# A change to a kernel

A Trainium2 kernel in Tile for eight cores. Each change is traced through the code before it is run; then its result is given, and at the end why.

## The inputs

From the reference program:

~~~python
kernel_name = 'mk_perceiver_d1_seqx_r8_d2a0ea'
~~~

The reference program's inputs, by name, type and shape, before any split over the cores:

~~~text
x: bfloat16 [128, 32, 128]
ctx_768: bfloat16 [128, 257, 96]
L0_xattn_Wq: bfloat16 [128, 1024]
L0_xattn_Wk: bfloat16 [96, 1024]
L0_xattn_Wv: bfloat16 [96, 1024]
L0_xattn_Wo: bfloat16 [1024, 128]
L0_xattn_bo: bfloat16 [128]
L0_attn_mix_k: bfloat16 [1, 1, 128]
L0_attn_mix_v: bfloat16 [1, 1, 128]
L0_attn_mix_r: bfloat16 [1, 1, 128]
L0_attn_W_key: bfloat16 [128, 128]
L0_attn_W_value: bfloat16 [128, 128]
L0_attn_W_receptance: bfloat16 [128, 128]
L0_attn_W_output: bfloat16 [128, 128]
L0_attn_time_decay: bfloat16 [16]
L0_attn_time_first: bfloat16 [16]
L0_ffn_Wr: bfloat16 [8, 128]
L0_ffn_br: bfloat16 [8]
L0_ffn_W1: bfloat16 [8, 512, 128]
L0_ffn_b1: bfloat16 [8, 512]
L0_ffn_W2: bfloat16 [8, 128, 512]
L0_ffn_b2: bfloat16 [8, 128]
~~~

## The kernel

This version passes the check below.

~~~python
from contextlib import nullcontext
from concourse import mybir
from concourse.masks import make_identity
dt = mybir.dt
F = mybir.ActivationFunctionType
A = mybir.AluOpType
AX = mybir.AxisListType
BF, FP = dt.bfloat16, dt.float32
G = 2
NB = 8
RAW = 2
SLOW = False
URG = 13
def input_shard_spec():
    ax = ("core_a", "core_b", "hbm")
    return {"x": (ax, None, None), "ctx_768": (ax, None, None)}
class K:
    pass
def load(nc, ins, cp):
    k = K()
    V, S, T, P, D = nc.vector, nc.scalar, nc.tensor, nc.gpsimd, nc.sync
    def c(shape, d, name):
        return cp.tile(shape, d, name=name)
    k.c = c
    k.x = c([128, G, 2, 128], BF, "x_in")
    k.wkT = c([128, 8, 96], BF, "wkT")
    k.wqT = c([128, 8, 128], BF, "wqT")
    k.wvT = c([128, 8, 96], BF, "wvT")
    k.ctxA = c([128, 16, 2, 128], BF, "ctxA")
    k.ctx = c([128, 16, 2, 96], BF, "ctx")
    k.cl = c([16, 96], BF, "cl")
    k.clw = c([1, RAW, 96], BF, "clw")
    k.clb = c([128, 16, 96], BF, "clb")
    k.wo = c([128, 8, 128], BF, "wo")
    k.bo_b = c([128, 128], BF, "bo_b")
    k.rwn = c([128, 4, 128], BF, "rwn")
    k.sm = c([48, 128], BF, "sm")
    k.td = c([1, 2, 16], BF, "td")
    k.wr = c([8, 129], BF, "wr")
    k.b2 = c([8, 128], BF, "b2")
    k.w1n = c([128, 32, 128], BF, "w1n")
    def ctx_load(eng, lo, hi):
        eng.dma_start(out=k.ctx[:, lo:hi].rearrange("p b j e -> p b (j e)"),
                      in_=ins["ctx_768"][lo:hi, 0:256, :].rearrange("b (p j) e -> p b (j e)", j=2))
    D.dma_start_transpose(k.wkT[:], ins["L0_xattn_Wk"][:, :])
    S.dma_start(out=k.x[:].rearrange("p a i c -> p a (i c)"),
                in_=ins["x"][:, :, :].flatten().rearrange("(a p ic) -> p a ic", a=G, p=128))
    S.dma_start(out=k.cl[:], in_=ins["ctx_768"][:, 256, :])
    D.dma_start_transpose(k.wqT[:], ins["L0_xattn_Wq"][:, :])
    for j in range(2):
        S.dma_start(out=k.ctxA[:, 0:RAW, j, 0:96],
                    in_=ins["ctx_768"][0:RAW, 0:256, :].rearrange("b (p j) e -> p b j e", j=2)[:, :, j])
    S.dma_start(out=k.clw[:], in_=ins["ctx_768"][0:RAW, 256, :].unsqueeze(0))
    D.dma_start(out=k.clb[:, RAW:], in_=ins["ctx_768"][RAW:, 256, :].partition_broadcast(128))
    ctx_load(D, RAW, 4)
    ctx_load(D, 4, 8)
    D.dma_start_transpose(k.wvT[:], ins["L0_xattn_Wv"][:, :])
    D.dma_start(out=k.wo[:], in_=ins["L0_xattn_Wo"][:, :].rearrange("(j p) c -> p j c", p=128))
    ctx_load(D, 8, 16)
    for n, w in enumerate(("W_key", "W_value", "W_receptance", "W_output")):
        D.dma_start(out=k.rwn[:, n, :], in_=ins["L0_attn_" + w][:, :])
    S.preload_act_table_set("natural_log_exp_and_others")
    return k
def load_small(nc, k, ins):
    P = nc.gpsimd
    for n, w in enumerate(("mix_k", "mix_v", "mix_r")):
        P.dma_start(out=k.sm[n:n + 1, :], in_=ins["L0_attn_" + w][0, :, :])
    P.dma_start(out=k.sm[3:35, :], in_=ins["L0_ffn_b1"][:, :].rearrange("e (c f) -> (e c) f", f=128))
    P.dma_start(out=k.td[:, 0, :], in_=ins["L0_attn_time_decay"][:].unsqueeze(0))
    P.dma_start(out=k.td[:, 1, :], in_=ins["L0_attn_time_first"][:].unsqueeze(0))
    P.dma_start(out=k.bo_b[:], in_=ins["L0_xattn_bo"][:].partition_broadcast(128))
def load_w1(nc, k, ins):
    P = nc.gpsimd
    for q in range(4):
        P.dma_start(out=k.w1n[:, 8 * q:8 * q + 8, :],
                    in_=ins["L0_ffn_W1"][2 * q:2 * q + 2, :, :].rearrange("e (c f) d -> f (e c) d", f=128))
    P.dma_start(out=k.wr[:, 0:128], in_=ins["L0_ffn_Wr"][:, :])
    P.dma_start(out=k.wr[:, 128:129], in_=ins["L0_ffn_br"][:].unsqueeze(1))
    P.dma_start(out=k.b2[:], in_=ins["L0_ffn_b2"][:, :])
def setup(nc, k, ps):
    c = k.c
    V, S, T, P, D = nc.vector, nc.scalar, nc.tensor, nc.gpsimd, nc.sync
    wz = c([128, 512], BF, "wz")
    V.memset(wz[:], 0.0)
    warm = ps.tile([128, 512], FP, name="warm", tag="psO", bufs=2)
    for _ in range(16):
        T.matmul(warm[:], lhsT=wz[:, 0:128], rhs=wz[:], start=True, stop=True)
    k.ident = c([128, 128], BF, "ident")
    make_identity(nc, k.ident[:])
    k.identf = c([128, 128], FP, "identf")
    P.tensor_copy(k.identf[:], k.ident[:])
    k.eps = c([128, 1], FP, "eps")
    V.memset(k.eps[:], 1e-5)
    V.memset(k.ctxA[:, :, :, 97:128], 0.0)
    V.memset(k.ctxA[:, :, :, 96:97], 1.0)
    k.ones = c([128, 128], BF, "ones")
    V.memset(k.ones[:], 0.0)
    V.memset(k.ones[0:1, :], 1.0)
    k.ln20 = c([128, 1], FP, "ln20")
    V.memset(k.ln20[:], -13.862943611198906)
    k.onec = c([128, 1], BF, "onec")
    V.memset(k.onec[:], 1.0)
    k.clr = c([128, RAW, 97], BF, "clr")
    V.memset(k.clr[:], 0.0)
    V.memset(k.clr[0:1, :, 96:97], 1.0)
    k.ctxT = c([128, 16, 2, 128], BF, "ctxT")
    k.M = c([128, 16, 128], BF, "M")
    V.memset(k.M[:, :, 96:128], 0.0)
    k.clT = c([128, 16], FP, "clT")
    k.clZ = c([128, 16], BF, "clZ")
    V.memset(k.clT[:], 0.0)
    V.memset(k.clZ[:], 0.0)
    k.os = [c([128, 2, 4, 128], BF, f"os{n}") for n in range(3)]
    for t in k.os:
        V.memset(t[:, :, :, 96:128], 0.0)
    k.VO = c([128, 16, 128], BF, "VO")
    V.memset(k.VO[96:128], 0.0)
    k.VOs = c([128, 128], BF, "VOs")
    V.memset(k.VOs[96:128, :], 0.0)
    k.q = [c([128, 16, 2, 128], BF, f"q{g}") for g in range(G)]
    k.OT = [c([128, NB, 512], BF, f"OT{g}") for g in range(G)]
    k.hs = [c([128, 4, 256], BF, f"hs{n}") for n in range(3)]
    k.xbo = c([128, G, 2, 128], FP, "xbo")
    k.rwT = c([128, 4, 128], BF, "rwT")
    k.woT = k.rwT[:, 3, :]
    k.w1m = c([128, 32, 128], BF, "w1m")
    k.w1T = c([128, 32, 128], BF, "w1T")
    k.w2T = c([128, 4, 1024], BF, "w2T")
    k.xn3 = [c([128, 2, 128], FP, f"xn3_{g}") for g in range(G)]
    k.x2T = [c([128, NB, 33], BF, f"x2T{g}") for g in range(G)]
    k.ekp = [c([128, NB, 33], FP, f"ekp{g}") for g in range(G)]
    k.ebp = [c([128, NB, 33], FP, f"ebp{g}") for g in range(G)]
    for g in range(G):
        for t in (k.x2T[g], k.ekp[g], k.ebp[g]):
            V.memset(t[:, :, 0:1], 0.0)
        V.memset(k.xn3[g][:, :, 0:1], 1.0)
def cl_prep(nc, k, ps):
    pc = ps.tile([96, 16], BF, name="pc", tag="mm", bufs=2)
    nc.tensor.transpose(pc[:], k.cl[:], k.ident[0:16, 0:16])
    nc.vector.tensor_copy(k.clT[0:96, :], pc[:])
    nc.vector.tensor_copy(k.clZ[0:96, RAW:], pc[:, RAW:])
def ctx_raw(nc, k, ps, lo, hi):
    for lo in range(lo, hi, 2):
        pt = ps.tile([128, 2, 2, 128], BF, name="pct", tag="mm", bufs=2)
        for b in range(2):
            for j in range(2):
                nc.tensor.transpose(pt[:, b, j, :], k.ctxA[:, lo + b, j, :], k.ident[:])
        for b in range(2):
            nc.vector.tensor_scalar(k.ctxT[:, lo + b], pt[:, b], k.clT[:, lo + b:lo + b + 1], None, A.subtract)
def ctx_sub(nc, k, lo, hi):
    nc.gpsimd.tensor_tensor(k.ctxA[:, lo:hi, :, 0:96], k.ctx[:, lo:hi],
                            k.clb[:, lo:hi].unsqueeze(2).to_broadcast([128, hi - lo, 2, 96]), A.subtract)
def ctx_tr(nc, k, lo, hi):
    nc.sync.dma_start_transpose(k.ctxT[:, lo:hi].rearrange("e b j p -> e (b j) p"),
                                k.ctxA[:, lo:hi].rearrange("p b j e -> p (b j e)"))
def fold_q(nc, k, ps):
    for t in range(2):
        pm = ps.tile([128, 2, 512], FP, name="pm", tag="S", bufs=2)
        for a in range(2):
            for q in range(4):
                h = 2 * (4 * a + q) + t
                nc.tensor.matmul(pm[:, a, 96 * q:96 * q + 96], lhsT=k.wqT[64 * t:64 * t + 64, h // 2, :],
                                 rhs=k.wkT[64 * t:64 * t + 64, h // 2, :], start=True, stop=True)
        dst = k.M[:, :, 0:96].rearrange("p (a q t) e -> p t a q e", a=2, t=2)[:, t]
        src = pm[:, :, 0:384].rearrange("p a (q e) -> p a q e", e=96)
        for a in range(2):
            if t:
                nc.scalar.activation(dst[:, a], src[:, a], F.Copy, scale=0.125)
            else:
                nc.vector.tensor_scalar(dst[:, a], src[:, a], 0.125, None, A.mult)
def fold_v(nc, k, ps):
    for j in range(4):
        pm = ps.tile([96, 4, 128], FP, name="pvo", tag="mm", bufs=2)
        for q in range(4):
            h = 2 * (4 * (j // 2) + q) + j % 2
            r0 = 64 * (h % 2)
            nc.tensor.matmul(pm[:, q, :], lhsT=k.wvT[r0:r0 + 64, h // 2, :], rhs=k.wo[r0:r0 + 64, h // 2, :],
                             start=True, stop=True)
        dst = k.VO[0:96].rearrange("p (a q t) e -> p a t q e", a=2, t=2)[:, j // 2, j % 2]
        if j == 2:
            nc.vector.tensor_copy(dst, pm[:])
        else:
            nc.scalar.activation(dst, pm[:], F.Copy)
        yield
    pm = ps.tile([96, 128], FP, name="pvs", tag="mm", bufs=2)
    for j in range(8):
        nc.tensor.matmul(pm[:], lhsT=k.wvT[:, j, :], rhs=k.wo[:, j, :], start=(j == 0), stop=(j == 7))
    nc.vector.tensor_copy(k.VOs[0:96, :], pm[:])
    yield
def prep_rwkv(nc, k, ps):
    c = k.c
    V, S, T, P, D = nc.vector, nc.scalar, nc.tensor, nc.gpsimd, nc.sync
    tdr = c([1, 2, 16, 8], BF, "tdr")
    V.tensor_copy(tdr[:], k.td[:].unsqueeze(3).to_broadcast([1, 2, 16, 8]))
    one = c([1, 1], BF, "one")
    V.memset(one[:], 1.0)
    yield
    smT = ps.tile([128, 48], BF, name="smT", tag="mm", bufs=2)
    T.transpose(smT[:, 0:35], k.sm[0:35, :], k.ident[0:35, 0:35])
    ptd = ps.tile([128, 2], FP, name="ptd", tag="psO", bufs=2)
    for n in range(2):
        T.matmul(ptd[:, n:n + 1], lhsT=tdr[:, n, :, :].rearrange("o h e -> o (h e)"), rhs=one[:],
                 start=True, stop=True)
    yield
    k.cols = c([128, 35], FP, "cols")
    V.tensor_copy(k.cols[:], smT[:, 0:35])
    k.om = c([128, 3], FP, "om")
    V.tensor_scalar(k.om[:], k.cols[:, 0:3], -1.0, 1.0, A.mult, A.add)
    k.eu = c([128, 4], FP, "eu")
    S.activation(k.eu[:, 0:2], ptd[:], F.Exp)
    S.activation(k.eu[:, 2:3], k.eu[:, 0:1], F.Exp, scale=-1.0)
    yield
    yield
    k.wc = c([128, 3], FP, "wc")
    V.tensor_scalar(k.wc[:, 0:1], k.eu[:, 2:3], 1e-7, None, A.max)
    V.tensor_tensor(k.wc[:, 1:2], k.wc[:, 0:1], k.eu[:, 1:2], A.mult)
    V.tensor_scalar(k.wc[:, 2:3], k.wc[:, 0:1], 1e-6, None, A.mult)
    dec = c([128, 33], FP, "dec")
    V.tensor_scalar(dec[:], k.tio[:], k.eu[:, 0:1], 87.3, A.mult, A.is_le)
    V.tensor_scalar(dec[:], dec[:], k.wc[:, 0:1], None, A.mult)
    V.memset(dec[:, 0:1], 0.0)
    V.memset(dec[:, 32:33], 0.0)
    k.dec1 = dec
    yield
def pool_pre(nc, k):
    c, P = k.c, nc.gpsimd
    k.tio = c([128, 33], FP, "tio")
    P.iota(k.tio[:], [[1, 33]], base=0, channel_multiplier=0, allow_small_or_imprecise_dtypes=True)
    k.blk = c([128, 128], BF, "blk")
    P.memset(k.blk[:], 1.0)
    bv = k.blk[:].rearrange("p (h e) -> p h e", e=8)
    P.affine_select(out=bv, in_=bv, pattern=[[-8, 16], [0, 8]], compare_op=A.is_ge, fill=0.0, base=0,
                    channel_multiplier=1)
    P.affine_select(out=bv, in_=bv, pattern=[[8, 16], [0, 8]], compare_op=A.is_ge, fill=0.0, base=7,
                    channel_multiplier=-1)
    k.rank = c([128, 8], FP, "rk")
    P.iota(k.rank[:], [[-1, 8]], base=8, channel_multiplier=0, allow_small_or_imprecise_dtypes=True)
def pool_rwkv(nc, k):
    c, P = k.c, nc.gpsimd
    P.tensor_tensor(k.xbo[:].rearrange("p a i c -> p (a i) c"), k.x[:].rearrange("p a i c -> p (a i) c"),
                    k.bo_b[:].unsqueeze(1).to_broadcast([128, 2 * G, 128]), A.add)
    k.wA = c([128, 3, 128], BF, "wA")
    k.wB = c([128, 3, 128], BF, "wB")
    for w, m in ((k.wA, k.cols), (k.wB, k.om)):
        P.tensor_tensor(w[:], k.rwT[:, 0:3, :], m[:, 0:3].unsqueeze(2).to_broadcast([128, 3, 128]), A.mult)
    k.dec = c([128, NB, 33], FP, "dec8")
    P.tensor_copy(k.dec[:], k.dec1[:].unsqueeze(1).to_broadcast([128, NB, 33]))
def pool_w1(nc, k):
    c, P = k.c, nc.gpsimd
    k.wrm = c([8, 128], FP, "wrm")
    for q in range(4):
        sl = slice(8 * q, 8 * q + 8)
        P.tensor_tensor(k.w1m[:, sl, 1:128], k.w1n[:, sl, 1:128],
                        k.w1n[:, sl, 0:1].to_broadcast([128, 8, 127]), A.subtract)
        P.tensor_copy(k.w1m[:, sl, 0], k.cols[:, 3 + 8 * q:11 + 8 * q])
    P.tensor_tensor(k.wrm[:], k.wr[:, 0:128], k.wr[:, 0:1].to_broadcast([8, 128]), A.subtract)
    P.tensor_copy(k.wrm[:, 0:1], k.wr[:, 128:129])
def w1_tr(nc, k, q):
    sl = slice(8 * q, 8 * q + 8)
    nc.sync.dma_start_transpose(k.w1T[:, sl, :], k.w1m[:, sl, :].rearrange("f n d -> f (n d)"))
def w2_tr(nc, k, ins, q):
    nc.sync.dma_start_transpose(k.w2T[:, :, 256 * q:256 * q + 256],
                                ins["L0_ffn_W2"][2 * q:2 * q + 2, :, :].rearrange("e d f -> (e d) f"))
def prep_router(nc, k, ps):
    pw = ps.tile([128, 8], FP, name="pw", tag="mm", bufs=2)
    nc.tensor.transpose(pw[:], k.wrm[:], k.identf[0:8, 0:8])
    k.wrh = k.c([128, 8], BF, "wrh")
    k.wrl = k.c([128, 8], BF, "wrl")
    nc.vector.tensor_copy(k.wrh[:], pw[:])
    nc.vector.tensor_tensor(k.wrl[:], pw[:], k.wrh[:], A.subtract)
def behind(tc, later, earlier):
    tc.add_manual_dep(later.ins, earlier.ins.name, mybir.DependencyInfo(
        mybir.DependencyClass.NoSync, mybir.DependencyReason.DATA), reason="order")
def ln_stats(nc, k, wp, src):
    V, S = nc.vector, nc.scalar
    st = wp.tile([128, 2, 6], FP, name="st")
    mv = wp.tile([128, 2, 2], FP, name="mv")
    for i in range(2):
        V.bn_stats(st[:, i, :], src[:, i, :])
    for i in range(2):
        V.bn_aggr(mv[:, i, :], st[:, i, :])
    rs = wp.tile([128, 2, 2], FP, name="rs")
    S.activation(rs[:, :, 0], mv[:, :, 1], F.Ln, bias=k.eps[:])
    S.activation(rs[:, :, 1], rs[:, :, 0], F.Exp, scale=-0.5)
    return mv, rs
def ln_apply(nc, src, dst, mr, c0=0):
    mv, rs = mr
    for i in range(2):
        nc.vector.tensor_scalar(dst[:, i, c0:], src[:, i, c0:], mv[:, i, 0:1], rs[:, i, 1:2], A.subtract, A.mult)
def qproj(nc, k, g, wp, ps, first):
    V, S, T, P = nc.vector, nc.scalar, nc.tensor, nc.gpsimd
    mr = ln_stats(nc, k, wp, k.x[:, g])
    yield
    yield
    xn = wp.tile([128, 2, 128], BF, name="xn")
    ln_apply(nc, k.x[:, g], xn, mr)
    yield
    pt = ps.tile([128, 2, 128], BF, name="pt", tag="mm", bufs=2)
    for i in range(2):
        T.transpose(pt[:, i, :], xn[:, i, :], k.ident[:])
    yield
    xnT = wp.tile([128, 256], BF, name="xnT")
    V.tensor_copy(xnT[:], pt[:].rearrange("p i n -> p (i n)"))
    yield
    q = k.q[g]
    if first:
        plan = ((0, 4, "S", S), (4, 2, "mm", V), (6, 4, "S", S), (10, 2, "mm", V), (12, 2, "psO", V), (14, 2, "psO", S))
    else:
        plan = [(h, 2, "mm", (S, V)[h // 2 % 2]) for h in range(0, 16, 2)]
    for h, n, tag, eng in plan:
        pq = ps.tile([128, n, 256], FP, name="pq" + tag, tag=tag, bufs=2)
        for u in range(n):
            T.matmul(pq[:, u, :], lhsT=k.M[:, h + u, :], rhs=xnT[:], start=True, stop=True)
        yield
        dst = q[:, h:h + n].rearrange("e h i p -> e h (i p)")
        if eng is S:
            S.activation(dst, pq[:], F.Copy)
        else:
            V.tensor_copy(dst, pq[:])
        yield
class Attn:
    def __init__(self, nc, k, wp, ps, slow):
        self.nc, self.k, self.wp, self.ps, self.slow = nc, k, wp, ps, slow
        self.s, self.p, self.nm = {}, {}, {}
    def S(self, b):
        nc, k, wp, ps = self.nc, self.k, self.wp, self.ps
        V, S, T = nc.vector, nc.scalar, nc.tensor
        q = k.q[b // NB]
        bl = b % NB
        cs = slice(16 * bl, 16 * bl + 16)
        sT = self.s[b] = ps.tile([128, 2, 512], FP, name="sT", tag="S", bufs=2)
        if self.slow:
            nm = wp.tile([128, 4], FP, name="nm")
            nmb = self.nm[b] = wp.tile([128, 4], BF, name="nmb")
            qb = wp.tile([128, 16, 2, 16], BF, name="qb")
            V.tensor_copy(qb[:], q[:, :, :, cs])
            qf = qb[:].rearrange("e h i p -> e (h i p)")
            for t in range(4):
                sn = ps.tile([128, 256], FP, name="sn", tag="mm", bufs=2)
                T.matmul(sn[:], lhsT=qf[:, 128 * t:128 * t + 128],
                         rhs=k.ctxT[:, b].rearrange("e j p -> e (j p)"), start=True, stop=True)
                V.tensor_reduce(nm[:, t:t + 1], sn[:], AX.X, A.max)
            V.tensor_scalar(nmb[:], nm[:], 0.0, -1.0, A.max, A.mult)
        for j in range(2):
            T.matmul(sT[:, j, :], lhsT=k.ctxT[:, b, j, :], rhs=q[:, :, :, cs], start=True, stop=not self.slow)
            if self.slow:
                for t in range(4):
                    T.matmul(sT[:, j, 128 * t:128 * t + 128], lhsT=nmb[:, t:t + 1].to_broadcast([128, 128]),
                             rhs=k.ident[:], start=False, stop=(t == 3))
    def E(self, b):
        pT = self.p[b] = self.wp.tile([128, 2, 512], BF, name="pT")
        self.nc.scalar.activation(pT[:], self.s[b][:], F.Exp)
    def O(self, b):
        nc, k, wp, ps = self.nc, self.k, self.wp, self.ps
        V, S, T = nc.vector, nc.scalar, nc.tensor
        raw, pT = b < RAW, self.p[b]
        o = self.o = ps.tile([128, 4, 97], FP, name="o", tag="psO", bufs=2)
        if self.slow:
            nmb = self.nm[b]
            el = ps.tile([1, 4, 128], FP, name="el", tag="mm", bufs=2)
            for t in range(4):
                T.matmul(el[:, t, :], lhsT=nmb[:, t:t + 1], rhs=k.ident[:], start=True, stop=True)
            er = wp.tile([1, 4, 128], BF, name="er")
            S.activation(er[:], el[:], F.Exp)
            self.last = wp.tile([128, 4], FP, name="last")
            S.activation(self.last[:], nmb[:], F.Exp)
        if raw:
            if self.slow:
                for t in range(4):
                    T.matmul(o[:, t, :], lhsT=er[:, t, :], rhs=k.clr[0:1, b, :], start=(t == 0), stop=False,
                             skip_group_check=True)
            else:
                T.matmul(o[:], lhsT=k.ones[:], rhs=k.clr[:, b, :].unsqueeze(1).to_broadcast([128, 4, 97]),
                         start=True, stop=False, skip_group_check=True)
        elif not self.slow:
            T.matmul(o[:, :, 96], lhsT=k.ones[:], rhs=k.ones[:, 0:4], start=True, stop=False, skip_group_check=True)
        for t in range(4):
            for j in range(2):
                T.matmul(o[:, t, :], lhsT=pT[:, j, 128 * t:128 * t + 128], rhs=k.ctxA[:, b, j, 0:97],
                         start=(self.slow and not raw and t == 0 and j == 0), stop=(j == 1), skip_group_check=True)
    def N1(self, b):
        k, o = self.k, self.o
        V = self.nc.vector
        r = k.r[:, b, :]
        if self.slow and b >= RAW:
            V.tensor_tensor(r, o[:, :, 96], self.last[:], A.add)
            V.reciprocal(r, r)
        else:
            V.reciprocal(r, o[:, :, 96])
    def N2(self, b):
        k, o = self.k, self.o
        self.nc.vector.tensor_tensor(k.os[(b // 2) % 3][:, b % 2, :, 0:96], o[:, :, 0:96],
                                     k.r[:, b, :].unsqueeze(2).to_broadcast([128, 4, 96]), A.mult)
    def late(self, b):
        return b % NB >= NB - (2, 4)[b // NB]
    def Xd(self, b):
        os, bl = self.k.os[(b // 2) % 3], b % NB
        self.nc.sync.dma_start_transpose(
            self.k.OT[b // NB][:, bl - 1:bl + 1, :].rearrange("e b (t n) -> e (b t) n", t=4),
            os[:].rearrange("n b t e -> n (b t e)"))
    def Xp(self, b):
        os, bl = self.k.os[(b // 2) % 3], b % NB
        pz = self.ps.tile([128, 4, 128], BF, name="pz", tag="psO", bufs=2)
        for t in range(4):
            self.nc.tensor.transpose(pz[:, t, :], os[:, bl % 2, t, :], self.k.ident[:])
        dst = self.k.OT[b // NB][:, bl, :]
        self.nc.scalar.activation(dst, pz[:].rearrange("e t n -> e (t n)"), F.Copy)
def rwkv(nc, k, g, wp, ps, at, x1s, x2s):
    V, S, T, P = nc.vector, nc.scalar, nc.tensor, nc.gpsimd
    if g == 0:
        yT = ps.tile([128, 2, 128], FP, name="yT", tag="mm", bufs=2)
    else:
        yT2 = ps.tile([128, 2, 512], FP, name="yT", tag="S", bufs=2)
        yT = yT2[:, 0, 0:256].rearrange("c (i n) -> c i n", i=2)
    OTv = k.OT[g][:].rearrange("e b (h i p) -> e h i b p", h=16, i=2)
    yv = (yT[:] if g == 0 else yT).rearrange("c i (b p) -> c i b p", b=NB)
    cl = k.clZ[:, g * NB:g * NB + NB].unsqueeze(1).unsqueeze(3).to_broadcast([128, 2, NB, 16])
    for lo, hi in ((0, 4), (4, 8)):
        T.matmul(yv[:, :, lo:hi], lhsT=k.VOs[:], rhs=cl[:, :, lo:hi], start=(lo == 0), stop=False,
                 skip_group_check=True)
        for h in range(16):
            T.matmul(yv[:, :, lo:hi], lhsT=k.VO[:, h, :], rhs=OTv[:, h, :, lo:hi], start=False, stop=(h == 15),
                     skip_group_check=True)
            if h == 7:
                yield
        if lo == 0:
            yield
    yield
    yS = wp.tile([128, 2, 128], FP, name="yS")
    S.activation(yS[:], yT[:] if g == 0 else yT, F.Copy)
    yield
    y = ps.tile([128, 2, 128], FP, name="y", tag=("mm", "psO")[g], bufs=2)
    for i in range(2):
        T.transpose(y[:, i, :], yS[:, i, :], k.identf[:])
    yield
    x1 = wp.tile([128, 2, 128], FP, name="x1")
    x1s[g] = x1
    V.tensor_tensor(x1[:], y[:], k.xbo[:, g], A.add)
    mr = ln_stats(nc, k, wp, x1)
    yield
    yield
    xn = wp.tile([128, 2, 128], BF, name="xn2")
    ln_apply(nc, x1, xn, mr)
    yield
    pt = ps.tile([128, 2, 256], BF, name="pt2", tag="mm", bufs=2)
    for i in range(2):
        T.transpose(pt[:, i, 0:128], xn[:, i, :], k.ident[:])
    yield
    x2T, ekp, ebp = k.x2T[g], k.ekp[g], k.ebp[g]
    for i in range(2):
        V.tensor_copy(x2T[:, :, 1:33].rearrange("c b (p i) -> c b p i", i=2)[:, :, :, i],
                      pt[:, i, 0:128].rearrange("c (b p) -> c b p", p=16))
    yield
    cur, prev = x2T[:, :, 1:33], x2T[:, :, 0:32]
    kv = ps.tile([128, 2, 256], FP, name="kv", tag="mm", bufs=2)
    pr = ps.tile([128, 256], FP, name="pr", tag="mm", bufs=2)
    for n, o in ((0, kv[:, 0, :]), (1, kv[:, 1, :]), (2, pr[:])):
        T.matmul(o, lhsT=k.wA[:, n, :], rhs=cur, start=True, stop=False)
        T.matmul(o, lhsT=k.wB[:, n, :], rhs=prev, start=False, stop=True)
    yield
    ek = wp.tile([128, 256], BF, name="ek")
    S.activation(ek[:], kv[:, 0, :], F.Exp)
    rc = wp.tile([128, 256], FP, name="rc")
    S.activation(rc[:], pr[:], F.Exp, scale=-1.0)
    P.tensor_scalar(rc[:], rc[:], 1e18, None, A.min)
    num0 = wp.tile([128, 256], FP, name="num0")
    V.tensor_tensor(ekp[:, :, 1:33], kv[:, 1, :].rearrange("c (b t) -> c b t", b=NB),
                    ek[:].rearrange("c (b t) -> c b t", b=NB), A.mult)
    P.tensor_scalar(num0[:].rearrange("c (b t) -> c b t", b=NB), ekp[:, :, 1:33], k.wc[:, 1:2], None, A.mult)
    yield
    eb = ps.tile([128, 256], FP, name="eb", tag="mm", bufs=2)
    T.matmul(eb[:], lhsT=k.blk[:], rhs=ek[:], start=True, stop=True)
    yield
    za = wp.tile([128, NB, 33], FP, name="za")
    zb = wp.tile([128, NB, 33], FP, name="zb")
    fl = lambda t: t[:].rearrange("c b t -> c (b t)")
    v3 = lambda t: t[:].rearrange("c (b t) -> c b t", b=NB)
    S.activation(ebp[:, :, 1:33], eb[:].rearrange("c (b t) -> c b t", b=NB), F.Copy)
    S.activation(rc[:], rc[:], F.Ln, bias=1.0)
    V.tensor_tensor_scan(fl(za), fl(ekp), fl(k.dec), 0.0, A.add, A.mult)
    V.tensor_tensor_scan(fl(zb), fl(ebp), fl(k.dec), 0.0, A.add, A.mult)
    yield
    yield
    S.activation(rc[:], rc[:], F.Exp, scale=-1.0)
    den = wp.tile([128, 256], FP, name="den")
    num = wp.tile([128, 256], FP, name="num")
    V.scalar_tensor_tensor(v3(den), ebp[:, :, 1:33], k.wc[:, 1:2], zb[:, :, 0:32], A.mult, A.add)
    V.tensor_scalar(den[:], den[:], k.wc[:, 2:3], None, A.max)
    S.activation(den[:], den[:], F.Ln, scale=2.0 ** -20)
    S.activation(den[:], den[:], F.Exp, scale=-1.0, bias=k.ln20[:])
    yield
    P.tensor_tensor(v3(num), v3(num0), za[:, :, 0:32], A.add)
    P.tensor_tensor(num[:], num[:], rc[:], A.mult)
    yield
    yield
    rw = wp.tile([128, 2, 128], BF, name="rw")
    V.tensor_tensor(rw[:], num[:].rearrange("c (q i) -> c i q", i=2), den[:].rearrange("c (q i) -> c i q", i=2),
                    A.mult)
    yield
    po = ps.tile([128, 2, 128], FP, name="po2", tag="mm", bufs=2)
    for i in range(2):
        T.matmul(po[:, i, :], lhsT=rw[:, i, :], rhs=k.woT, start=True, stop=True)
    yield
    x2 = wp.tile([128, 2, 128], FP, name="x2")
    x2s[g] = x2
    V.tensor_tensor(x2[:], po[:], x1[:], A.add)
    yield
class Ffn:
    def __init__(self, nc, k, g, wp, ps, x2, outb, split):
        self.nc, self.k, self.g, self.wp, self.ps, self.x2, self.outb = nc, k, g, wp, ps, x2, outb
        self.split, self.hp, self.hs, self.y = split, {}, {}, {}
    def pre1(self):
        nc, k, g, wp, ps, x2 = self.nc, self.k, self.g, self.wp, self.ps, self.x2
        V, S, T = nc.vector, nc.scalar, nc.tensor
        mr = ln_stats(nc, k, wp, x2)
        yield
        ln_apply(nc, x2, k.xn3[g], mr, c0=1)
        pt = ps.tile([128, 2, 128], FP, name="pt3", tag="mm", bufs=2)
        for i in range(2):
            T.transpose(pt[:, i, :], k.xn3[g][:, i, :], k.identf[:])
        yield
        self.xb = wp.tile([128, 256], BF, name="xb")
        V.tensor_copy(self.xb[:], pt[:].rearrange("p i n -> p (i n)"))
        self.xl = wp.tile([128, 256], BF, name="xl")
        V.tensor_tensor(self.xl[:], pt[:].rearrange("p i n -> p (i n)"), self.xb[:], A.subtract)
        yield
    def pre2(self):
        nc, k, g, wp, ps = self.nc, self.k, self.g, self.wp, self.ps
        V, S, T = nc.vector, nc.scalar, nc.tensor
        pl = ps.tile([128, 2, 8], FP, name="plg", tag="mm", bufs=2)
        for i in range(2):
            ti = slice(128 * i, 128 * i + 128)
            T.matmul(pl[:, i, :], lhsT=self.xb[:, ti], rhs=k.wrh[:], start=True, stop=False)
            T.matmul(pl[:, i, :], lhsT=self.xb[:, ti], rhs=k.wrl[:], start=False, stop=False)
            T.matmul(pl[:, i, :], lhsT=self.xl[:, ti], rhs=k.wrh[:], start=False, stop=True)
        mx = wp.tile([128, 2], FP, name="mx")
        lg = wp.tile([128, 2, 8], FP, name="lg")
        V.tensor_reduce(mx[:], pl[:], AX.X, A.max)
        V.tensor_tensor(lg[:], pl[:], mx[:].unsqueeze(2).to_broadcast([128, 2, 8]), A.is_equal)
        V.tensor_tensor(lg[:], lg[:], k.rank[:].unsqueeze(1).to_broadcast([128, 2, 8]), A.mult)
        mx2 = wp.tile([128, 2], FP, name="mx2")
        V.tensor_reduce(mx2[:], lg[:], AX.X, A.max)
        self.oh = wp.tile([128, 2, 8], FP, name="oh")
        ohb = wp.tile([128, 2, 8], BF, name="ohb")
        V.tensor_tensor(self.oh[:], lg[:], mx2[:].unsqueeze(2).to_broadcast([128, 2, 8]), A.is_equal)
        V.tensor_copy(ohb[:], self.oh[:])
        yield
        poh = ps.tile([8, 256], BF, name="poh", tag="mm", bufs=2)
        for i in range(2):
            T.transpose(poh[:, 128 * i:128 * i + 128], ohb[:, i, :], k.ident[:])
        yield
        ohT = wp.tile([8, 256], BF, name="ohT")
        V.tensor_copy(ohT[:], poh[:])
        yield
        pb = ps.tile([128, 2, 128], FP, name="pb", tag="mm", bufs=2)
        for i in range(2):
            T.matmul(pb[:, i, :], lhsT=ohT[:, 128 * i:128 * i + 128], rhs=k.b2[:], start=True, stop=True)
        yield
        V.tensor_tensor(self.acc[:], pb[:], self.acc[:], A.add)
        yield
    def W1(self, e):
        k, ps = self.k, self.ps
        if self.split:
            self.hp[e] = [ps.tile([128, 2, 256], FP, name="hp" + t, tag=t, bufs=2) for t in ("S", "mm")]
            out = [self.hp[e][q // 2][:, q % 2, :] for q in range(4)]
        else:
            self.hp[e] = ps.tile([128, 4, 256], FP, name="hp", tag="S", bufs=2)
            out = [self.hp[e][:, q, :] for q in range(4)]
        for q in range(4):
            self.nc.tensor.matmul(out[q], lhsT=k.w1T[:, 4 * e + q, :], rhs=self.xb[:], start=True, stop=True)
    def R(self, e):
        hs = self.hs[e] = self.k.hs[e % 3]
        S, V = self.nc.scalar, self.nc.vector
        if self.split:
            S.activation(hs[:, 0:2], self.hp[e][0][:], F.Relu)
            if e not in (0, 7):
                S.activation(hs[:, 2:4], self.hp[e][1][:], F.Relu)
            else:
                V.tensor_scalar(hs[:, 2:4], self.hp[e][1][:], 0.0, None, A.max)
        else:
            S.activation(hs[:], self.hp[e][:], F.Relu)
    def W2(self, e):
        k, hs = self.k, self.hs[e]
        y = self.y[e] = self.ps.tile([128, 2, 128], FP, name="yf", tag="psO", bufs=2)
        for i in range(2):
            for q in range(4):
                self.lw = self.nc.tensor.matmul(y[:, i, :], lhsT=hs[:, q, 128 * i:128 * i + 128],
                                      rhs=k.w2T[:, q, 128 * e:128 * e + 128], start=(q == 0), stop=(q == 3))
    def Y(self, e):
        y = self.y[e]
        if e == 0:
            self.acc = self.wp.tile([128, 2, 128], FP, name="acc")
        acc = self.acc
        for i in range(2):
            self.nc.vector.scalar_tensor_tensor(self.outb.o(self.g, i) if e == 7 else acc[:, i, :], y[:, i, :],
                                                self.oh[:, i, e:e + 1], (acc if e else self.x2)[:, i, :],
                                                A.mult, A.add)
def adv(gens, n=1):
    while n and gens:
        try:
            next(gens[0])
            n -= 1
        except StopIteration:
            gens.pop(0)
def both(a, b):
    live = [a, b]
    while live:
        for g in list(live):
            try:
                next(g)
                yield
            except StopIteration:
                live.remove(g)
def drain(gens):
    while gens:
        adv(gens)
def mark(nc, k, wp, flag):
    V = nc.vector
    ok = wp.tile([128, 64], BF, name="ok")
    V.tensor_scalar(ok[:], k.r[:].rearrange("p b t -> p (b t)"), 1e-25, None, A.is_ge)
    V.tensor_reduce(flag, ok[:], AX.X, A.min)
def unsafe(nc, k, wp, ps, flags, bad):
    V, T = nc.vector, nc.tensor
    ok = wp.tile([128, 8], BF, name="okc")
    V.tensor_copy(ok[:], flags)
    yield
    pf = ps.tile([1, 8], FP, name="pf", tag="mm", bufs=2)
    T.matmul(pf[:], lhsT=k.onec[:], rhs=ok[:], start=True, stop=True)
    yield
    mn = wp.tile([1, 1], FP, name="mn")
    V.tensor_reduce(mn[:], pf[:], AX.X, A.min)
    V.tensor_scalar(bad[:], mn[:], 127.5, None, A.is_lt)
    yield
class Ends:
    def __init__(self, tc, cp, out):
        self.tc, self.nc = tc, tc.nc
        self.of = out[:, :, :].flatten().rearrange("(r a p ic) -> a p r ic", r=8, a=G, p=128)
        self.mine = [cp.tile([128, 258], BF, name=f"mine{g}") for g in range(G)]
        self.every = [cp.tile([128, 8, 258], BF, name=f"every{g}") for g in range(G)]
    def o(self, g, i):
        return self.mine[g][:, 128 * i:128 * i + 128]
    def send(self, g):
        src, dst = self.mine[g], self.every[g]
        with self.tc.collective(replica_groups=[list(range(8))], shared_outs=[dst[:]], sems=1) as cc:
            cc.remote_dma_broadcast_einops(dst[:], src[:], remote_sem=cc.sems[0], repeat="R p f -> S p R f")
            cc.wait_inc(cc.sems[0], 16, acquire=[dst[:]])
        self.nc.sync.dma_start(out=self.of[g], in_=dst[:, :, 0:256])
def again(nc, k, wp, ps, outb):
    at = Attn(nc, k, wp, ps, True)
    for b in range(16):
        at.S(b)
        at.E(b)
        at.O(b)
        at.N1(b)
        at.N2(b)
        at.Xp(b)
    x1, x2 = [None] * G, [None] * G
    for g in range(G):
        drain([rwkv(nc, k, g, wp, ps, at, x1, x2)])
        f = Ffn(nc, k, g, wp, ps, x2[g], outb, False)
        drain([f.pre1()])
        p2 = f.pre2()
        next(p2)
        for e in range(8):
            f.W1(e)
            f.R(e)
            f.W2(e)
            f.Y(e)
            if e == 3:
                drain([p2])
def body(tc, nc, k, ins, wp, ps, outb, slow, man):
    V, S, T, P, D = nc.vector, nc.scalar, nc.tensor, nc.gpsimd, nc.sync
    at = Attn(nc, k, wp, ps, slow)
    x1, x2 = [None] * G, [None] * G
    setup(nc, k, ps)
    load_small(nc, k, ins)
    pool_pre(nc, k)
    q0 = qproj(nc, k, 0, wp, ps, True)
    adv([q0], 5)
    fold_q(nc, k, ps)
    V.tensor_copy(k.clr[0:1, :, 0:96], k.clw[:])
    cl_prep(nc, k, ps)
    ctx_raw(nc, k, ps, 0, RAW)
    drain([q0])
    for lo, hi in ((2, 4), (4, 8), (8, 12)):
        ctx_sub(nc, k, lo, hi)
    load_w1(nc, k, ins)
    ctx_sub(nc, k, 12, 16)
    tr = D.dma_start_transpose
    sp = {0: [lambda: ctx_tr(nc, k, 8, 12)],
          1: [lambda: tr(k.rwT[:], k.rwn[:].rearrange("o n c -> o (n c)")), lambda: ctx_tr(nc, k, 12, 16)],
          6: [lambda: w2_tr(nc, k, ins, 0)], 7: [lambda: w2_tr(nc, k, ins, 1)],
          8: [lambda: w1_tr(nc, k, 0), lambda: w2_tr(nc, k, ins, 2)],
          9: [lambda: w2_tr(nc, k, ins, 3)], 10: [lambda: w1_tr(nc, k, 1)],
          12: [lambda: w1_tr(nc, k, 2)], 13: [lambda: w1_tr(nc, k, 3)]}
    ctx_tr(nc, k, 2, 4)
    ctx_tr(nc, k, 4, 8)
    fv = fold_v(nc, k, ps)
    adv([fv], 2)
    at.S(0)
    at.E(0)
    at.S(1)
    drain([fv])
    drain([prep_rwkv(nc, k, ps)])
    man.__exit__(None, None, None)
    man = tc.manual_schedule(engines={mybir.EngineType.SP, mybir.EngineType.Pool})
    man.__enter__()
    fill = [qproj(nc, k, 1, wp, ps, False)]
    r0, r1 = rwkv(nc, k, 0, wp, ps, at, x1, x2), rwkv(nc, k, 1, wp, ps, at, x1, x2)
    for b in range(16):
        if b == 4:
            pool_rwkv(nc, k)
            pool_w1(nc, k)
        if b == 8:
            drain(fill)
            fill.append(r0)
        with tc.high_priority() if b >= URG else nullcontext():
            if b + 1 < 16:
                at.E(b + 1)
            at.O(b)
        if b == 6:
            drain(fill)
        with tc.high_priority() if b >= URG else nullcontext():
            if b + 2 < 16:
                at.S(b + 2)
            if b > 0 and at.late(b - 1):
                at.Xp(b - 1)
        adv(fill, 1 if b < 8 else 2)
        with tc.high_priority() if b >= URG else nullcontext():
            at.N1(b)
        adv(fill, 1 if b < 8 else 2)
        with tc.high_priority() if b >= URG else nullcontext():
            at.N2(b)
        if not at.late(b) and b % 2:
            at.Xd(b)
        for f in sp.get(b, []):
            f()
        adv(fill, 3 if b < 6 else 2 if b < 8 else 3)
    prep_router(nc, k, ps)
    with tc.high_priority():
        at.Xp(15)
    drain(fill)
    man.__exit__(None, None, None)
    fill = [r1]
    adv(fill, 10)
    f = Ffn(nc, k, 0, wp, ps, x2[0], outb, False)
    drain([f.pre1()])
    p2 = f.pre2()
    for e in range(8):
        if e == 5:
            for g in range(G):
                nc.gpsimd.memset(outb.mine[g][:, 256:258], 1.0)
            mark(nc, k, wp, outb.mine[0][:, 256:257])
        adv(fill, 4)
        f.W1(e)
        f.R(e)
        f.W2(e)
        if e == 0:
            next(p2)
        f.Y(e)
        if e == 3:
            drain([p2])
        if e == 4:
            drain(fill)
            f1 = Ffn(nc, k, 1, wp, ps, x2[1], outb, True)
            fill = [f1.pre1()]
    drain(fill)
    outb.send(0)
    f = f1
    p2 = f.pre2()
    bad = wp.tile([1, 1], dt.int32, name="bad")
    chk = [unsafe(nc, k, wp, ps, outb.every[0][:, :, 256], bad)]
    with tc.manual_schedule():
        f.W1(0)
        f.R(0)
        f.W1(1)
        next(p2)
        for e in range(8):
            f.W2(e)
            if e < 7:
                f.R(e + 1)
            f.Y(e)
            if e < 6:
                f.W1(e + 2)
            adv([p2], 1)
            if e > 2:
                adv(chk, 1)
    outb.send(1)
    with tc.If(nc.values_load(bad[0:1, 0:1], min_val=0, max_val=1) != 0):
        again(nc, k, wp, ps, outb)
        outb.send(0)
        outb.send(1)
def kernel(tc, ins, outs):
    nc = tc.nc
    out = outs[0]
    with tc.sbuf_pool(name="cst", bufs=1) as cp, tc.sbuf_pool(name="wrk", bufs=2) as wp, \
            tc.psum_pool(name="ps", bufs=1) as ps:
        outb = Ends(tc, cp, out)
        man = tc.manual_schedule()
        man.__enter__()
        k = load(nc, ins, cp)
        k.tc = tc
        k.r = cp.tile([128, 16, 4], FP, name="r_all")
        body(tc, nc, k, ins, wp, ps, outb, SLOW, man)
~~~

## The check

Each version is built for the chip and then run in the instruction-level simulator with its race detector on. The run must end, and the outputs must be finite and agree with the reference within bounds. A version can fail by a data race, a semaphore race, a deadlock, NaN or inf, wrong values, a read of memory that it has not written, or a refusal by the build. The simulator fills memory that was never written with NaN and refuses most reads of bytes that still belong to an earlier tile. Tile gives a tile its slot at its first write; tiles of one tag take their slots in the order in which the code first writes them, while other ready work may be reordered; a deadlock over slots is found when the kernel is built.

## Change 1, to the kernel above

~~~diff
--- before.py
+++ after.py
@@ -711,7 +711,7 @@
         if b == 4:
             pool_rwkv(nc, k)
             pool_w1(nc, k)
-        if b == 8:
+        if b == 7:
             drain(fill)
             fill.append(r0)
         with tc.high_priority() if b >= URG else nullcontext():
~~~

### Trace

1. The diff has one hunk, in the main loop of `body`. `if b == 8:` becomes `if b == 7:`, guarding `drain(fill)` and `fill.append(r0)`. It moves the issue point of generator `r0` (`rwkv` for g = 0), which touches `yT` (tag "mm"), `k.OT[0]`, `k.VO`, `k.VOs`, `k.clZ`. No shape, tag or semaphore is edited.

2. Is `fill` empty at the new point? `fill` begins as `[qproj(nc, k, 1, ...)]`. has it as the only entry, and in trip 4 the `adv` calls run it to exhaustion and pop it, ahead of the line `if b == 6: drain(fill)` and before `at.S(8)` needs `k.q[1]`. At b = 7 the drain does nothing and `r0` becomes the only entry. The new drain cuts nothing short.

3. How far does `r0` get in trip 7? `adv(fill, 1 if b < 8 else 2)` runs twice, giving one step each, and the last `adv(fill, 3 if b < 6 else 2 if b < 8 else 3)` gives two. That is four steps. Formerly trip 7 advanced nothing, and the first step came in trip 8.

4. What do those steps do?
   - Step one allocates `yT`, then for (lo, hi) = (0, 4) issues the `k.VOs` matmul and h = 0..7, yielding at `if h == 7`.
   - Step two issues h = 8..15 and yields at `if lo == 0`.
   - Step three, for (4, 8), issues the `k.VOs` matmul and h = 0..7 with `rhs=OTv[:, h, :, lo:hi]`.
   - Step four issues h = 8..15 and yields after the loop.

   So by the end of trip 7 every read of `k.OT[0]` blocks 0..7 is in the program.

5. Who writes those blocks, and when? `late(b)` for b < 8 is `b % 8 >= 6`. `Xd` runs for odd b that are not late: Xd(1) writes blocks 0:2, Xd(3) writes 2:4, Xd(5) writes 4:6. All three precede trip 7. Block 6 comes from `Xp(6)`, called by `if b > 0 and at.late(b - 1)` at b = 7, ahead of that trip's first `adv`. Those blocks close by program order: the dependency tracker orders each read after its earlier write.

6. Is block 7 written before steps three and four? It comes from `Xp(7)`, called when b - 1 = 7, that is at b = 8. Its source `k.os[0][:, 1]` is filled by `N2(7)` in trip 7, but the transpose and the Copy into `k.OT[0][:, 7, :]` are written only in the next trip. Steps three and four therefore name columns 512·7..512·7+511 of each partition's OT row before any line writes them. In the unedited order, `Xp(7)` in trip 8 stood before that trip's first `adv`, so the read followed the write.

7. Could scheduling rescue the read? Dependencies follow the order in which the code traces accesses. The matmul traced first has no producer for block 7; the later Copy gets a write-after-read edge and must wait for those matmuls. Freedom to reorder ready work cannot put the Copy first. No high-priority block covers b = 7 or 8, since `URG = 13`.

8. What do the bytes hold? `k.OT` tiles are in `cp`, `bufs=1`, each with its own name. `setup` clears `x2T`, `ekp`, `ebp`, and parts of `os` and `VO`, but no memset touches `OT`. The tile already has its slot from Xd(1), and with `bufs=1` and its own name it shares that slot with no other tile, so this is neither another tile's data nor an unallocated tile. Block 7 is never-written memory, which the simulator fills with NaN.

9. Where does the NaN go? The Trainium skill's TensorE page has the matmul multiply and add partial sums across the contraction, so a NaN moving column makes its output column NaN, whatever the zero rows of `VO`. It lands in `yv[:, :, 4:8]` for the eighth block, then `yS`, `y`, `x1`, the layer norms and the output.

10. Could a slot cycle come first? `yT` takes one of two "mm" slots after qproj's users have finished; the loop's `sT` uses "S", and `o` and `pz` use "psO". `Xp(7)` waits on matmuls that do not wait on it. No cycle follows.

11. Forecast: the certain fault on every schedule is the premature read of `k.OT[0]` block 7. It is a read of unwritten bytes by cause, but inside an allocated, partly written tile it should show as NaN in the projection result. No other fault competes.

Verdict before the run: it produces NaN or inf (chance of passing: 3 in 100).

### Result

The version read memory that it had not written, or went out of bounds.

~~~text
concourse.bass_interp.WorkerFailure: Worker process crashed during simulation: 1 (exit code 1), 2 (exit code 1), 3 (exit code 1), 4 (exit code 1), 5 (exit code 1), 6 (exit code 1), 7 (exit code 1), 8 (exit code 1)
Worker 1 raised RuntimeError: Attempt to read data for sbuf tensor OT0_204 (id: 47) accessed memory that's partially uninitialized
(The other workers' errors are in this exception's `raised`, and on stderr.)
~~~

## Trying a fix

Step 6 found this fault. The message's OT0_204 is `k.OT[0]`, and its "partially uninitialized" bytes are block 7, which step 8 left unwritten. The repair must hold back `r0`'s third and fourth steps until `Xp(7)`; the last `adv` of trip 7 is what reaches them.

~~~diff
--- before.py
+++ after.py
@@ -736,5 +736,5 @@
         for f in sp.get(b, []):
             f()
-        adv(fill, 3 if b < 6 else 2 if b < 8 else 3)
+        adv(fill, 3 if b < 6 else 0 if b < 8 else 3)
     prep_router(nc, k, ps)
     with tc.high_priority():
~~~

Trip 7 now gives `r0` two steps, which read only blocks 0 to 3, already written. Steps three and four fall in trip 8 after `Xp(7)`. Trip 6 loses nothing, since `fill` is empty there. The later steps come two earlier than in the passing kernel; their inputs from `pool_rwkv` date from trip 4, and the "mm" order is unchanged. Little risk remains beyond the scheduler's new placement. Chance of passing: 94 in 100.

The patched version passed the check.

The run confirms that two steps of `r0` in trip 7, with the other two after `Xp(7)`, pass the check; the patched version was not run on a chip. The patch cures the fault; the only wait that it brings back is the one that the passing kernel had, of the reads of block 7 on the Copy in `Xp(7)`. It gives up two of the four steps that the change moved into trip 7. The count also falls to 0 in trip 6, where `fill` is already empty. No other place needs mending.

## Why change 1 failed

A dependency runs from an earlier traced write to a later traced read; Tile takes it from the order in which the code names the accesses. Before the change `r0` entered `fill` at b = 8, after the trip-7 steps, so `Xp(7)` stood before all its reads of block 7.

The result on a chip would be wrong too: `yT` would be summed from bytes that attention never produced for that block.

The trace in hindsight. The cause was right, but the forecast outcome was not: NaN was forecast, and the result is a refused read of unwritten memory. Steps 3 to 6 decided it, and their counts hold.

Step 9 is false in "It lands in `yv[:, :, 4:8]`": the simulator stopped at the read, so no NaN reached `yS` or the output. Step 11 is false in "it should show as NaN in the projection result": the read itself raised the error, although the tile was allocated and partly written. Step 8 is loose in a detail that decides nothing: of `x2T`, `ekp` and `ebp`, `setup` clears only the first column of each block, by `V.memset(t[:, :, 0:1], 0.0)`.

The result bears out step 10: the kernel was built and simulated, so no slot cycle stopped the build. The patched version passed with the start of `r0` still at b = 7, so the early start was sound for its first two steps.

To carry over. When a generator's start is moved to an earlier loop trip, count the steps it takes there and check that each buffer slice it reads has its writing line earlier in program order. A read that takes in unwritten bytes of a partly written tile may be refused at once, before any NaN can spread; a read of its written bytes alone is not refused for that.
